# A change to a kernel

A Trainium2 kernel in raw Bass. Each change is traced through the code before it is run; then its result is given, and at the end why.

## The inputs

The reference program's inputs, by name, type and shape:

~~~text
x: float32 [32, 100, 512]
ctx_512: float32 [32, 361, 128]
L0_attn_wq: float32 [512, 16, 128]
L0_attn_wk: float32 [512, 16, 128]
L0_attn_wv: float32 [512, 16, 128]
L0_attn_wo: float32 [16, 128, 512]
L0_attn_q_scale: float32 [128]
L0_attn_k_scale: float32 [128]
L0_xattn_Wq: float32 [512, 512]
L0_xattn_Wkv_expand: float32 [1024, 128]
L0_xattn_Wout: float32 [512, 512]
L0_ffn_Wg: float32 [1408, 512]
L0_ffn_Wu: float32 [1408, 512]
L0_ffn_Wd: float32 [512, 1408]
L0_ffn_Wr: float32 [8, 512]
L0_ffn_Ag: float32 [8, 16, 512]
L0_ffn_Bg: float32 [8, 1408, 16]
L0_ffn_Au: float32 [8, 16, 512]
L0_ffn_Bu: float32 [8, 1408, 16]
L0_ffn_Ad: float32 [8, 16, 1408]
L0_ffn_Bd: float32 [8, 512, 16]
~~~

## The kernel

This version passes the check below. Parts that the changes do not touch are left out, as marked.

~~~python
from contextlib import ExitStack
import numpy as np
import concourse.bass as bass
from concourse import mybir
ALU = mybir.AluOpType
ACT = mybir.ActivationFunctionType
AX = mybir.AxisListType
F32 = mybir.dt.float32
F16 = mybir.dt.float16
BF16 = mybir.dt.bfloat16
P = 128
S = 100
E = 512
KC = E // P
H = 16
D = 128
HG = 4
NHG = H // HG
GB = 5
TILES = 25
# ... lines 21 to 23 left out
ROWS = 112
# ... lines 25 to 29 left out
FC = F // P
NE = 8
R = 16
L = 128
CD = E // H
# ... lines 35 to 37 left out
MEM = 53208
def tiles_of(nb):
    n = -(-nb * S // P)
    assert nb * S % n == 0
    return n, nb * S // n
# ... lines 43 to 58 left out
def decoder_layer(nc, x, wq, wk, wv, wo, q_scale, k_scale, ctxT_in, cwq, cwkv_in, cwo, wg, wu, wd,
                  ag, au, ad, bg, bu, bd, wr, x1, out):
    NB = x.shape[0] // S
    FULL, REST = NB // GB, NB % GB
    NT, TM = tiles_of(GB)
    GS = GB * S
    STEPS, ALL = NHG * NB, NHG * TILES
    assert NB * S == TILES * P and NB == 32
    with ExitStack() as ctx:
# ... lines 68 to 72 left out
        class Cut:
            def __init__(self, at):
                self.at = at
            def __call__(self, shape, dt=F32):
                n = int(np.prod(shape))
                words = n if dt == F32 else (n + 1) // 2
                ap = mem[:, self.at:self.at + words]
                self.at += words
                assert self.at <= MEM, self.at
                if dt != F32:
                    ap = ap.bitcast(dt)
                names = "abcd"[:len(shape)]
                sizes = {k: v for k, v in zip(names, shape)}
                return ap.rearrange(f"p ({' '.join(names)}) -> p {' '.join(names)}", **sizes)
        cut = Cut(0)
        ident = cut([P])
        ident16 = cut([P], BF16)
        mask = cut([HG, S], BF16)
# ... lines 91 to 105 left out
        cut = Cut(w0_at)
# ... lines 107 to 110 left out
        ag_hi, ag_lo = cut([KC, P], F16), cut([KC, P], F16)
        au_hi, au_lo = cut([KC, P], F16), cut([KC, P], F16)
# ... lines 113 to 123 left out
        cut = Cut(stages_at)
# ... lines 125 to 131 left out
        assert cut.at <= w1_at
        cut = Cut(w1_at)
# ... lines 134 to 138 left out
        hb_hi, hb_lo = cut([FC, GS], F16), cut([FC, GS], F16)
        shared_end = cut.at
        coT_hi, coT_lo = cut([KC, GS], F16), cut([KC, GS], F16)
        nrm = Cut(cut.at)([NT, E])
# ... lines 143 to 153 stand in the diff
        spread = Cut(cut.at)([NT, 4, NE, R])
        gb = cut([GS])
        ub = cut([GS])
# ... lines 157 to 160 left out
        tmp = cut([4, GS])
        cut = Cut(a_rest)
        xr = cut([3, E])
        probs = cut([HG, S])
        assert cut.at <= hb_at
        cut = Cut(hb_at)
        stage_b = Cut(cut.at)([2, 2048])
        cut = Cut(cut.at + -cut.at % 8)
        pT = cut([2, 2 * HG, ROWS], F16)
        p_split = cut([2, 2, HG, D], F16)
        assert cut.at <= hb_at + 2048
        cut = Cut(hb_at + 2048)
        xin = cut([3, E])
        cut = Cut(hb_at + 4096)
        cut = Cut(cut.at + -cut.at % 8)
# ... lines 176 to 191 left out
        mx = cut([HG])
        den = cut([HG])
        rden = cut([HG])
        ps = ctx.enter_context(nc.psum_tensor("ps", [P, 8, 512], F32))
        ps_v, ps_s, ps_w, ps_o = (ps[:, b, :] for b in range(4, 8))
        names = ("ident0 ident half scales qks wld0 wld1 whi wlo xin0 xin1 xin2 bst mv var rstd xn lnT xhi "
                 "xlo qp kp sqq sqk ss ms rr qf khi klo qhi qlo qkT0 qkT1 vp ve vb0 vb1 s mx sub exp den rden "
# ... lines 199 to 205 stand in the diff
        block = ctx.enter_context(nc.Block())
        FIRST_STEP = projected_step(0) - 4
        def turned_tile(n):
# ... lines 209 to 251 left out
        def fills_b(n):
            return sum(slot_b(k) == slot_b(n) for k in range(n + 1))
        def before_b(n):
            return max([k for k in range(n) if slot_b(k) == slot_b(n)], default=-1)
        def b_pieces_split(n):
            return [k for k, at in enumerate(B_SPLIT) if at == n]
        def b_pieces_loaded(n):
            return [k for k, at in enumerate(B_SPLIT) if at - 1 == n]
        def over_groups(eng, group):
            with eng.Fori(0, FULL - 1) as g:
                group(g, GB, GB)
            group(FULL - 1, GB, REST)
            if REST:
# ... lines 265 to 278 stand in the diff
            return [t for t in range(nt) if -(-(t + 1) * tm // S) <= nb - 1]
        w_src = [w.rearrange("(c p) n -> p c n", p=P) for w in (wq, wk, wv)]
        wo_src = wo.rearrange("(h d) n -> d h n", d=D)
# ... lines 282 to 285 left out
        def piece(k, hi):
# ... lines 287 to 291 left out
        B_PIECES = []
# ... lines 293 to 321 left out
        def beside_first(b):
            return range(len(B_PIECES))[B_IN_A + 2 * b:B_IN_A + 2 * b + 2]
        LINKS = 18
        @block.sync
        def _(sp):
# ... lines 327 to 337 left out
            def load_piece_b(n):
                src, chunks, width, _ = B_PIECES[n]
# ... lines 340 to 423 left out
            def layer(g, nb, nxt):
                nt, tm = tiles_of(nb)
                t0 = sp.snap(g * GS) if nxt == GB else g * GS
                b0 = sp.snap(g * GB) if nxt == GB else g * GB
                if nxt:
                    ahead, keys = rows_of(x1[GS:, :], t0, nxt), keys_of(b0, nxt, GB)
                    sp.wait_ge(c["v"], g * GB + nb)
                    load_keys(keys, nxt)
                    sp.wait_ge(c["moved"], g + 1)
                    sp.wait_ge(c["yn"], g * 2 * NT + 2 * nt)
                    load_rows(yn, ahead, nxt, "yn_in")
                    sp.wait_ge(c["lnT"], (g + 1) * 2 * NT + tiles_of(nxt)[0])
                    load_rows(yn, ahead, nxt, "y")
                sp.wait_ge(c["add"], g * NT + nt)
                b0 = sp.snap(g * GB) if nxt == GB else g * GB
                sp.dma_start(rows_of(out, b0 * S, nb), y[0:tm, 0:nt, :]).then_inc(c["out"], 16)
# ... lines 440 to 448 left out
        def _(pool):
# ... lines 450 to 452 left out
            pool.affine_select(out=ident[:, :], in_=ident[:, :], compare_op=ALU.not_equal, fill=1.0,
                               base=0, pattern=[[-1, P]], channel_multiplier=1).then_inc(s["ident"], 1)
# ... lines 455 to 459 left out
            pool.affine_select(out=ident16[:, :], in_=ident16[:, :], compare_op=ALU.not_equal,
                               fill=1.0, base=0, pattern=[[-1, P]],
                               channel_multiplier=1).then_inc(c["mask"], 1)
            pool.affine_select(out=mask[0:S, :, :], in_=mask[0:S, :, :], compare_op=ALU.is_ge,
                               fill=-1e30, base=0, pattern=[[0, HG], [-1, S]],
                               channel_multiplier=1).then_inc(c["mask"], 1)
# ... lines 466 to 473 left out
            def norm(n):
                pool.wait_ge(s["rden"], n + 1)
                pool.tensor_tensor(probs[0:S, :, :], probs[0:S, :, :],
                                   rden[0:S, :].unsqueeze(2).to_broadcast([S, HG, S]),
                                   ALU.mult).then_inc(s["norm"], 1)
            def probs_lo(n):
                pool.wait_ge(s["phi"], n + 1)
                pool.tensor_tensor(p_split[0:S, n % 2, 1, :, 0:S], probs[0:S, :, :],
                                   p_split[0:S, n % 2, 0, :, 0:S], ALU.subtract).then_inc(s["plo"], 1)
# ... lines 483 to 500 left out
            def layer(g, nb, nxt):
                gs = nb * S
                for j in range(FC):
                    for i in range(3):
                        if i == 0:
                            pool.wait_ge(c["sg0"], g * FC + j + 1)
                            pool.wait_ge(c["ub"], g * FC + j + 1)
                        else:
                            pool.wait_ge(c["sgs"], g * 2 * FC + 2 * j + i)
                            pool.wait_ge(c["us"], g * 2 * FC + 2 * j + i)
                        if j:
                            pool.wait_ge(c["hlo"], g * 3 * FC + 3 * (j - 1) + i + 1)
                        pool.tensor_tensor(hh[:, i, 0:gs], gate[:, i, 0:gs],
                                           ub[:, 0:gs] if i == 0 else up[:, i - 1, 0:gs],
                                           ALU.mult).then_inc(c["h"], 1)
                    if nxt and j == LN_STATS_CHUNK:
                        nt, tm = tiles_of(nxt)
                        power(0, nt, tm, (g + 1) * (NT + 1) + 1)
                if nxt:
# ... lines 520 to 531 stand in the diff
                    pool.wait_ge(c["out"], g * 16)
                pool.wait_ge(c["x2"], g * NT + nt)
                pool.tensor_tensor(y[0:tm, 0:nt, :], yn[0:tm, 0:nt, :],
                                   one[0:tm, :].unsqueeze(2).to_broadcast([tm, nt, E]),
                                   ALU.mult).then_inc(c["moved"], 1)
            cross_attention(0, GB, 0)
            over_groups(pool, layer)
        @block.scalar
        def _(act):
            def split_hi(k):
                act.wait_ge(s[f"wld{k % 2}"], 16 * (k // 2 + 1))
                if k >= 8:
                    act.wait_ge(s["w"], TILES * (k // 4 - 1))
                act.activation(piece(k, True), stages[:, k % 2, :, :], ACT.Copy,
                               scale=W_SCALE).then_inc(s["whi"], 1)
            def split_b_hi(n):
# ... lines 548 to 551 left out
                elif n == 6:
# ... lines 553 to 559 left out
                elif n == 15:
                    act.wait_ge(s["vp"], ALL)
                    act.wait_ge(s["kp"], ALL)
                else:
                    act.wait_ge(s["w"], ALL)
# ... lines 565 to 570 left out
            def rows_hi(u):
                act.wait_ge(s["lnT"], u + 1)
                act.activation(xT_hi[:, :, u * P:(u + 1) * P],
                               bank("rows", u).rearrange("p (c t) -> p c t", c=KC),
                               ACT.Copy).then_inc(s["xhi"], 1)
# ... lines 576 to 610 left out
            def take_o_hi(n):
# ... lines 612 to 619 left out
                op.then_inc(s["ohi"], 1)
# ... lines 621 to 639 left out
            def row_hi(count, t, tm, bank):
                act.wait_ge(c["lnT"], count + t + 1)
                act.activation(yT_hi[:, :, t * tm:(t + 1) * tm],
                               ps[:, bank, 0:KC * tm].rearrange("p (c t) -> p c t", c=KC),
                               ACT.Copy).then_inc(c["lnhi"], 1)
            def cross_attention(g, nb, last_nb):
# ... lines 646 to 649 left out
                for b in range(nb):
                    act.wait_ge(c["v"], g * GB + b + 1)
                    act.activation(cv[0:S, b, :], ps[0:S, 2 + b % 2, :], ACT.Copy,
                                   scale=CV_SCALE).then_inc(c["ve"], 1)
                if last_nb:
                    act.wait_ge(c["dsum"], g)
                    act.activation(d_hi[:, 0:last_nb * S], tmp[:, 0, 0:last_nb * S],
                                   ACT.Copy).then_inc(c["dhi"], 1)
                for m in range(KC):
                    act.wait_ge(c["qp"], g * KC + m + 1)
# ... lines 660 to 687 stand in the diff
                nt, tm = tiles_of(nb)
                gs = nb * S
                act.wait_ge(c["top"], g + 1)
                act.activation(rt["p"][0:tm, 0:nt, :], rt["p"][0:tm, 0:nt, :],
                               ACT.Exp).then_inc(c["rexp"], 1)
                for k in range(4):
                    act.wait_ge(c["mT"], g * 4 + k + 1)
                    act.activation(msk[:, k, 0:gs], ps[:, 2 + k % 2, 0:gs],
                                   ACT.Copy).then_inc(c["mTe"], 1)
                for i in range(4):
                    act.wait_ge(c["am"], g * 4 + i + 1)
                    act.activation(am_hi[:, i, 0:gs], tmp[:, i, 0:gs], ACT.Copy).then_inc(c["ahi"], 1)
                def half_h(i, jj):
# ... lines 701 to 703 left out
                    act.activation(hb_hi[:, jj, 0:gs] if i == 0 else hs_hi[:, i - 1, 0:gs],
                                   hh[:, i, 0:gs], ACT.Copy).then_inc(c["hhi"], 1)
                for j in range(FC):
                    act.wait_ge(c["base"], g * 2 * FC + 2 * j + 1)
                    if j:
                        act.wait_ge(c["gs"], g * 2 * FC + 2 * j)
                    act.activation(gb[:, 0:gs], ps[:, 0, 0:gs], ACT.Copy).then_inc(c["gb"], 1)
# ... lines 711 to 717 left out
                    act.wait_ge(c["base"], g * 2 * FC + 2 * j + 2)
# ... lines 719 to 731 left out
                else:
                    act.wait_ge(c["dsum"], g + 1)
# ... lines 734 to 737 left out
        def _(dve):
# ... lines 739 to 743 left out
            def split_b_lo(n):
                _, _, _, parts = B_PIECES[n]
                dve.wait_ge(c["whi"], n + 1)
                for hi, lo, a, b in parts:
                    src = stage_b[:, slot_b(n), a:b]
                    if len(hi.shape) == 3:
                        src = src.rearrange("p (c n) -> p c n", c=hi.shape[1])
                    op = dve.scalar_tensor_tensor(out=lo, in0=src, scalar=W_SCALE, in1=hi,
                                                  op0=ALU.mult, op1=ALU.subtract)
                op.then_inc(c["wlo"], 1)
# ... lines 754 to 805 left out
            def subtract_max(n):
                sc = ps_s[0:S, 0:HG * S].rearrange("p (h t) -> p h t", h=HG)
                dve.wait_ge(s["s"], n + 1)
                dve.tensor_reduce(mx[0:S, :], sc, AX.X, ALU.max).then_inc(s["mx"], 1)
# ... lines 810 to 862 left out
            def row_lo(count, t, tm, bank):
                dve.wait_ge(c["lnhi"], count + t + 1)
                dve.tensor_tensor(yT_lo[:, :, t * tm:(t + 1) * tm],
                                  ps[:, bank, 0:KC * tm].rearrange("p (c t) -> p c t", c=KC),
                                  yT_hi[:, :, t * tm:(t + 1) * tm], ALU.subtract).then_inc(c["lnlo"], 1)
# ... lines 868 to 875 left out
            for n in range(FIRST_STEP, STEPS + 3):
# ... lines 877 to 887 left out
                if n == -4:
                    dve.wait_ge(s["scales"], 32)
                    dve.tensor_tensor(qks[:, :], qf[:, 0, :], qf[:, 1, :],
                                      ALU.mult).then_inc(s["qks"], 1)
# ... lines 892 to 906 left out
                for k in b_pieces_split(n):
                    split_b_lo(k)
                for u in projected_at(n):
                    sum_squares(u, 0)
                if n == B_STATS:
                    first_stats(0, GB)
                if n == B_NORM:
                    first_rows(0, GB)
            def add_out(g, t, tm):
# ... lines 916 to 922 stand in the diff
                dve.wait_ge(c["ad"], g * FC + FC)
                for i in range(2):
                    dve.scalar_tensor_tensor(out=tmp[:, i, 0:gs], in0=ps[:, 6 + i, 0:gs],
                                             scalar=LORA / W_SCALE, in1=msk[:, 2 + i, 0:gs],
                                             op0=ALU.mult, op1=ALU.mult).then_inc(c["dt"], 1)
                dve.wait_ge(c["dt"], g * 2 + 2)
                dve.tensor_tensor(tmp[:, 0, 0:gs], tmp[:, 0, 0:gs], tmp[:, 1, 0:gs],
                                  ALU.add).then_inc(c["dsum"], 1)
                dve.wait_ge(c["dhi"], g + 1)
                dve.tensor_tensor(d_lo[:, 0:gs], tmp[:, 0, 0:gs], d_hi[:, 0:gs],
                                  ALU.subtract).then_inc(c["dlo"], 1)
            def cross_attention(g, nb, last_nb):
                nt, tm = tiles_of(nb)
                gs = nb * S
                for t in range(min(nt, 2)):
                    row_lo(g * 2 * NT, t, tm, t)
                for m in range(KC):
                    dve.wait_ge(c["ck"], g * KC + m + 1)
                    dve.tensor_copy(ckT[:, m, 0:gs], ps[:, 2 + m, 0:gs]).then_inc(c["cke"], 1)
                for t in range(2, nt):
# ... lines 943 to 972 stand in the diff
                                             scalar=1 / (CV_SCALE * W_SCALE), in1=yn[0:tm, t, :],
                                             op0=ALU.mult, op1=ALU.add).then_inc(c["x2"], 1)
                    dve.wait_ge(c["x2"], g * NT + t + 1)
# ... lines 976 to 1016 stand in the diff
                dve.wait_ge(c["rl"], g + 1)
                chain = [g * LINKS]
                def link(ins):
# ... lines 1020 to 1022 left out
                def wide(name):
                    return col[name][0:tm, 0:nt].unsqueeze(2).to_broadcast([tm, nt, NE])
                dve.wait_ge(c["rank"], NE)
                lg, p, a, z = (rt[n][0:tm, 0:nt, :] for n in "lpab")
                link(dve.tensor_scalar(lg, ps[0:tm, 6, 0:nt * NE].rearrange("p (t e) -> p t e", e=NE),
                                       1 / (X_SCALE * W_SCALE), None, ALU.mult))
                link(dve.tensor_reduce(col["m"][0:tm, 0:nt], lg, AX.X, ALU.max))
                dve.tensor_tensor(p, lg, wide("m"), ALU.subtract).then_inc(c["top"], 1)
# ... lines 1031 to 1034 left out
                for k, w in enumerate(("w1", "w2")):
# ... lines 1036 to 1039 left out
                    link(dve.tensor_tensor(sel[k][0:tm, 0:nt, :], a, wide("m"), ALU.is_equal))
                    link(dve.tensor_tensor(sel[2 + k][0:tm, 0:nt, :], sel[k][0:tm, 0:nt, :], wide(w),
                                           ALU.mult))
                    if k == 0:
                        link(dve.scalar_tensor_tensor(out=p, in0=sel[0][0:tm, 0:nt, :], scalar=-2.0,
                                                      in1=p, op0=ALU.mult, op1=ALU.add))
                for k in range(4):
                    dve.tensor_copy(spread[0:tm, 0:nt, k, :, :],
                                    sel[k][0:tm, 0:nt, :].unsqueeze(3).to_broadcast([tm, nt, NE, R])
                                    ).then_inc(c["spread"], 1)
                for i in range(4):
                    if i == 0:
                        dve.wait_ge(c["mTe"], g * 4 + 4)
                        dve.wait_ge(c["a"], g * 2 + 2)
                    dve.scalar_tensor_tensor(out=tmp[:, i, 0:gs], in0=ps[:, 4 + i // 2, 0:gs],
                                             scalar=X_SCALE * LORA / (X_SCALE * W_SCALE),
                                             in1=msk[:, i % 2, 0:gs], op0=ALU.mult,
                                             op1=ALU.mult).then_inc(c["am"], 1)
                for i in range(4):
                    dve.wait_ge(c["ahi"], g * 4 + i + 1)
                    dve.tensor_tensor(am_lo[:, i, 0:gs], tmp[:, i, 0:gs], am_hi[:, i, 0:gs],
                                      ALU.subtract).then_inc(c["alo"], 1)
                def lo_h(i, j):
# ... lines 1063 to 1065 left out
                    dve.tensor_tensor(lo, hh[:, i, 0:gs], hi, ALU.subtract).then_inc(c["hlo"], 1)
                for j in range(FC):
# ... lines 1068 to 1070 left out
                    for i in (1, 2):
# ... lines 1072 to 1075 left out
                        dve.tensor_tensor(gate[:, i, 0:gs], ps[:, 2 * i, 0:gs], gb[:, 0:gs],
                                          ALU.add).then_inc(c["gs"], 1)
                        dve.wait_ge(c["ub"], g * FC + j + 1)
                        dve.scalar_tensor_tensor(out=up[:, i - 1, 0:gs], in0=ps[:, 2 * i + 1, 0:gs],
                                                 scalar=H_SCALE / (X_SCALE * W_SCALE),
                                                 in1=ub[:, 0:gs], op0=ALU.mult,
                                                 op1=ALU.add).then_inc(c["us"], 1)
# ... lines 1083 to 1099 left out
        def _(pe):
            pe.wait_ge(s["ident"], 1)
            def three(out_ap, pairs):
                mm = None
                for i, (ah, al, bh, bl) in enumerate(pairs):
                    pe.matmul(out_ap, ah, bh, start=(i == 0), stop=False)
                    pe.matmul(out_ap, ah, bl, start=False, stop=False)
                    mm = pe.matmul(out_ap, al, bh, start=False, stop=(i == len(pairs) - 1))
# ... lines 1108 to 1112 left out
            def turn_rows(u):
                pe.wait_ge(s["xn"], u + 1)
                bank_free("rows", u)
                for e in range(KC):
                    mm = pe.transpose(bank("rows", u)[:, e * P:(e + 1) * P], xin[:, u % 3, e * P:(e + 1) * P],
# ... lines 1118 to 1130 left out
            def scores(n):
                hg, b = divmod(n, NB)
                u, first = hg * TILES + (b * S + S - 1) // P, hg * TILES + b * S // P
                at = first % SLOTS * P + b * S % P
                for k in (u - 1, u):
                    if k >= 0:
                        pe.wait_ge(s[f"qkT{k % 2}"], turned(k))
                if n:
                    pe.wait_ge(s["sub"], n)
                for h in range(HG):
                    q_hi, q_lo, k_hi, k_lo = (qkT[:, i * HG + h, at:at + S] for i in range(4))
                    mm = three(ps_s[0:S, h * S:(h + 1) * S], [(q_hi, q_lo, k_hi, k_lo)])
                mm.then_inc(s["s"], 1)
# ... lines 1144 to 1154 left out
            def mix_values(n):
# ... lines 1156 to 1163 left out
                for h in range(HG):
                    a, b = h * D, (h + 1) * D
                    mm = three(ps_o[:, h * S:(h + 1) * S],
                               [(v[0:S, n % 3, 0, a:b], v[0:S, n % 3, 1, a:b],
                                 pT[0:S, n % 2, h, 0:S], pT[0:S, n % 2, HG + h, 0:S])])
                mm.then_inc(s["o"], 1)
            def project_wo(w):
# ... lines 1171 to 1173 left out
                pe.wait_ge(s["olo"], hg * NB + (t * P + P - 1) // S + 1)
                if w:
                    pe.wait_ge(s["add"], w)
# ... lines 1177 to 1192 left out
            pe.wait_ge(s["add"], ALL)
            pe.wait_ge(c["wlo"], B_FIRST)
            pe.wait_ge(c["wkv"], 16)
            pe.wait_ge(c["mask"], 5)
            def turn_row(count, src, t, tm, bank):
                pe.wait_ge(c["yn"], count + t + 1)
                for e in range(KC):
                    mm = pe.transpose(ps[:, bank, e * tm:(e + 1) * tm],
                                      src[0:tm, t, e * P:(e + 1) * P], ident[0:tm, 0:tm])
                mm.then_inc(c["lnT"], 1)
            def chunks(w):
                return [w[:, e, :] for e in range(KC)]
            def wide(out_ap, w_hi, w_lo, a, b, gs):
                return three(out_ap, [(w_hi[e][:, a:b], w_lo[e][:, a:b],
                                       yT_hi[:, e, 0:gs], yT_lo[:, e, 0:gs]) for e in range(KC)])
            def project_out(g, piece, tm):
# ... lines 1209 to 1223 stand in the diff
                pe.wait_ge(c["hlo"], g * 3 * FC + 3 * j + 3)
                for i in range(2):
                    pe.matmul(ps[:, 6 + i, 0:gs], ad_hi[:, j, :], hs_hi[:, i, 0:gs],
# ... lines 1227 to 1229 left out
                    mm = pe.matmul(ps[:, 6 + i, 0:gs], ad_lo[:, j, :], hs_hi[:, i, 0:gs],
                                   start=False, stop=(j == FC - 1))
                mm.then_inc(c["ad"], 1)
            def cross_attention(g, nb, last_nb):
                nt, tm = tiles_of(nb)
                gs = nb * S
                made = [0]
                def some_out(n):
                    for _ in range(n if last_nb else 0):
                        project_out(g - 1, made[0], tiles_of(last_nb)[1])
                        made[0] += 1
# ... lines 1241 to 1250 left out
                for m in range(KC):
                    pe.matmul(ps[:, 2 + m, 0:gs], cwkv[:, m * P:(m + 1) * P], ctxT[:, 0:gs],
                              start=True, stop=True).then_inc(c["ck"], 1)
                if last_nb:
                    down_factors(g - 1, last_nb * S, FC - 1)
                for t in range(2, nt):
                    pe.wait_ge(c["lnlo"], g * 2 * NT + t - 1)
                    turn_row(g * 2 * NT, yn, t, tm, t % 2)
                for b in range(nb):
                    if b < 2:
                        pe.wait_ge(c["cke"], g * KC + b + 1)
                    else:
                        pe.wait_ge(c["ve"], g * GB + b - 1)
                    pe.matmul(ps[0:S, 2 + b % 2, :], ctxT[:, b * S:(b + 1) * S], cwkv[:, E:2 * E],
                              start=True, stop=True).then_inc(c["v"], 1)
                pe.wait_ge(c["lnlo"], g * 2 * NT + nt)
                for m in range(KC):
                    if m == 2:
# ... lines 1269 to 1337 stand in the diff
                        (yT_hi[:, e, t * tm:(t + 1) * tm], yT_lo[:, e, t * tm:(t + 1) * tm],
                         wr_hi[:, e, :], wr_lo[:, e, :]) for e in range(KC)])
                mm.then_inc(c["rl"], 1)
                wide(ps[:, 4, 0:gs], chunks(ag_hi), chunks(ag_lo), 0, P, gs).then_inc(c["a"], 1)
                wide(ps[:, 5, 0:gs], chunks(au_hi), chunks(au_lo), 0, P, gs).then_inc(c["a"], 1)
                if last_nb:
                    pe.wait_ge(c["add"], (g - 1) * NT + tiles_of(last_nb)[0])
            def layer(g, nb, nxt):
                nt, tm = tiles_of(nb)
                gs = nb * S
                for k in range(4):
                    pe.wait_ge(c["spread"], g * 4 + k + 1)
                    if k >= 2:
                        pe.wait_ge(c["mTe"], g * 4 + k - 1)
                    for t in range(nt):
                        mm = pe.transpose(ps[:, 2 + k % 2, t * tm:(t + 1) * tm],
                                          spread[0:tm, t, k, :, :].rearrange("p e r -> p (e r)"),
                                          ident[0:tm, 0:tm])
                    mm.then_inc(c["mT"], 1)
                for j in range(FC):
# ... lines 1358 to 1361 left out
                    wide(ps[:, 0, 0:gs], wg_hi, wg_lo, f0, f1, gs).then_inc(c["base"], 1)
                    if j:
                        pe.wait_ge(c["ub"], g * FC + j)
                    wide(ps[:, 1, 0:gs], wu_hi, wu_lo, f0, f1, gs).then_inc(c["base"], 1)
# ... lines 1366 to 1426 left out
~~~

## The check

Each version is built for the chip and then run in the instruction-level simulator with its race detector on. The run must end, and the outputs must be finite and agree with the reference within bounds. A version can fail by a data race, a semaphore race, a deadlock, NaN or inf, wrong values, a read of memory that it has not written, or a refusal by the build. The simulator fills memory that was never written with NaN and refuses most reads of bytes that still belong to an earlier tile.

## Change 1, to the kernel above

~~~diff
--- before.py
+++ after.py
@@ -143,11 +143,13 @@
         qpT = cut([KC, GS])
         ckT = cut([KC, GS])
         cv = cut([GB, E])
-        cprobs = cut([4, HG, S])
         cpT = cut([4, HG, S])
-        cmx = cut([4, HG])
-        cden = cut([4, HG])
-        crden = cut([4, HG])
+        co, cden_r = cut([KC, S]), cut([KC, S])
+        mxT = cut([S])
+        cut = Cut(MEM - 560)
+        minus = cut([HG, S])
+        ones = cut([CD])
+        mxs = cut([4, CD])
         cut = Cut(shared_end)
         am_hi, am_lo = cut([4, GS], F16), cut([4, GS], F16)
         msk = cut([4, GS])
@@ -199,7 +201,7 @@
                  "norm phi plo pz pT0 pT1 vlo o ohi olo w xr0 xr1 xr2 add st0 st1 st2")
         s = {n: sem("s_" + n) for n in names.split()}
         names = ("wld0 wld1 whi wlo wkv mask rank y yn_in ctx out bst mv var rstd yn lnT lnhi lnlo "
-                 "qp qpe ck cke v ve sc mx sub exp den rden norm pT pTe pv ohi olo w x2 "
+                 "qp qpe ck cke v ve const sc mx mxT mxe st exp causal pv rden co ohi olo w x2 "
                  "rl top rexp chain spread mT mTe a am ahi alo base gb sg0 ub lora gs us sgs "
                  "h hhi hlo ad dt dsum dhi dlo yp add moved")
         c = {n: sem("c_" + n) for n in names.split()}
@@ -265,14 +267,19 @@
                 group(FULL, REST, 0)
         LN_STATS_CHUNK, LN_ROWS_CHUNK = FC - 5, FC - 4
         OUT_PIECES = NT * (FC + 1)
-        OUT_AT, OUT_AFTER = {}, (6, 6)
+        OUT_FIRST, OUT_AT, OUT_AFTER = 4, {}, {}
+        OUT_AT[GB] = [[4, 1, 3]] + [[3, 1, 3]] * (GB - 2) + [[3, 1, 0]]
+        OUT_AT[REST] = [[8, 2, 5]] + [[6, 1, 5]] * (REST - 2) + [[8, 2, 0]]
         for nb in (GB, REST):
-            n = (OUT_PIECES - sum(OUT_AFTER)) // (nb + 1) // 6
-            OUT_AT[nb] = [[0, 0, 0, 0, 6 * n]] + [[n, n, n, n, 2 * n]] * (nb - 1) + [[n, n, n, 0, 3 * n]]
-            assert sum(map(sum, OUT_AT[nb])) + sum(OUT_AFTER) == OUT_PIECES
+            rest = OUT_PIECES - OUT_FIRST - sum(map(sum, OUT_AT[nb]))
+            OUT_AFTER[nb] = (rest - rest // 2, rest // 2)
         def out_tiles_at(b, nb, last_nb):
-            done = [sum(map(sum, OUT_AT[nb][:n])) // (FC + 1) for n in (max(b - 1, 0), b)]
-            return range(*done) if last_nb else range(0)
+            made = [OUT_FIRST + sum(map(sum, OUT_AT[nb][:n])) + sum(OUT_AT[nb][n][:2])
+                    for n in range(nb)] + [OUT_PIECES - OUT_AFTER[nb][1], OUT_PIECES]
+            done = [0] + [n // (FC + 1) for n in made]
+            return range(done[b], done[b + 1]) if last_nb else range(0)
+        def out_bank(t):
+            return (7, 4)[t % 2]
         QP_BANKS = (0, 1, 4, 5)
         def early_tiles(nb):
             nt, tm = tiles_of(nb)
@@ -520,12 +527,24 @@
                     cross_attention(g + 1, nxt, nb)
             def cross_attention(g, nb, last_nb):
                 nt, tm = tiles_of(nb)
+                if not last_nb:
+                    pool.wait_ge(s["add"], ALL)
+                pool.memset(ones[0:S, :], 1.0).then_inc(c["const"], 1)
+                pool.memset(mxs[0:S, :, :], 0.0).then_inc(c["const"], 1)
+                pool.memset(minus[:, :, :], 0.0).then_inc(c["const"], 1)
+                for i in range(4):
+                    pool.wait_ge(c["const"], g * 7 + 3 + i)
+                    pool.affine_select(out=minus[:, :, :], in_=minus[:, :, :],
+                                       compare_op=ALU.not_equal, fill=-1.0, base=-i * CD,
+                                       pattern=[[-1, HG], [0, S]],
+                                       channel_multiplier=1).then_inc(c["const"], 1)
                 for b in range(nb):
                     for i in range(4):
-                        pool.wait_ge(c["rden"], g * 4 * GB + 4 * b + i + 1)
-                        pool.tensor_tensor(cprobs[0:S, i, :, :], cprobs[0:S, i, :, :],
-                                           crden[0:S, i, :].unsqueeze(2).to_broadcast([S, HG, S]),
-                                           ALU.mult).then_inc(c["norm"], 1)
+                        pool.wait_ge(c["exp"], g * 4 * GB + 4 * b + i + 1)
+                        pool.affine_select(out=cpT[0:S, i, :, :], in_=cpT[0:S, i, :, :],
+                                           compare_op=ALU.is_ge, fill=0.0, base=0,
+                                           pattern=[[0, HG], [1, S]],
+                                           channel_multiplier=-1).then_inc(c["causal"], 1)
                 for t in range(nt):
                     power(t, t + 1, tm, g * (NT + 1) + t + 2)
                 if last_nb:
@@ -660,28 +679,22 @@
                     act.activation(qpT[:, m, 0:gs], ps[:, QP_BANKS[m], 0:gs], ACT.Copy,
                                    scale=float(CD) ** -0.5 / (X_SCALE * W_SCALE)
                                    ).then_inc(c["qpe"], 1)
-                for b in range(nb + 1):
-                    for i in range(4):
-                        if b:
-                            r = 4 * (b - 1) + i
-                            act.wait_ge(c["pT"], g * 4 * GB + r + 1)
-                            if b >= 2:
-                                act.wait_ge(c["pv"], g * 4 * GB + 4 * (b - 1))
-                            act.activation(cpT[0:S, i, :, :],
-                                           ps[0:S, 4 + i % 2, 0:HG * S].rearrange(
-                                               "p (h t) -> p h t", h=HG),
-                                           ACT.Copy).then_inc(c["pTe"], 1)
-                        if b < nb:
-                            act.wait_ge(c["sub"], g * 4 * GB + 4 * b + i + 1)
-                            act.activation(cprobs[0:S, i, :, :], cprobs[0:S, i, :, :],
-                                           ACT.Exp).then_inc(c["exp"], 1)
+                def take_o(b):
+                    act.wait_ge(c["co"], g * GB + b + 1)
+                    act.activation(coT_hi[:, :, b * S:(b + 1) * S], co[:, :, :],
+                                   ACT.Copy).then_inc(c["ohi"], 1)
+                for b in range(nb):
                     for n in (beside_first(b) if not last_nb else []):
                         split_b_hi(n)
                     if b:
-                        act.wait_ge(c["pv"], g * 4 * GB + 4 * b)
-                        act.activation(coT_hi[:, :, (b - 1) * S:b * S],
-                                       ps[:, 6, 0:KC * S].rearrange("p (c t) -> p c t", c=KC),
-                                       ACT.Copy).then_inc(c["ohi"], 1)
+                        act.wait_ge(c["pv"], g * GB + b)
+                        take_o(b - 1)
+                    for i in range(4):
+                        act.wait_ge(c["st"], g * 4 * GB + 4 * b + i + 1)
+                        act.activation(cpT[0:S, i, :, :],
+                                       ps[0:S, i, 0:HG * S].rearrange("p (h t) -> p h t", h=HG),
+                                       ACT.Exp).then_inc(c["exp"], 1)
+                take_o(nb - 1)
                 for t in range(nt):
                     row_hi(g * 2 * NT + nt, t, tm, t)
             def layer(g, nb, nxt):
@@ -916,7 +929,7 @@
                 if t == 0:
                     dve.wait_ge(c["moved"], g + 1)
                 dve.wait_ge(c["yp"], g * NT + t + 1)
-                dve.scalar_tensor_tensor(out=y[0:tm, t, :], in0=ps[0:tm, 7, :],
+                dve.scalar_tensor_tensor(out=y[0:tm, t, :], in0=ps[0:tm, out_bank(t), :],
                                          scalar=1 / (H_SCALE * W_SCALE), in1=y[0:tm, t, :],
                                          op0=ALU.mult, op1=ALU.add).then_inc(c["add"], 1)
             def sum_down(g, gs):
@@ -943,30 +956,35 @@
                     row_lo(g * 2 * NT, t, tm, t % 2)
                 if last_nb:
                     sum_down(g - 1, last_nb * S)
+                def largest_scores(b, i):
+                    n = g * 4 * GB + 4 * b + i
+                    if b and i == 0:
+                        dve.wait_ge(c["mxT"], g * GB + b)
+                    dve.wait_ge(c["sc"], n + 1)
+                    dve.tensor_reduce(mxs[0:S, i, 0:HG],
+                                      ps[0:S, i, 0:HG * S].rearrange("p (h t) -> p h t", h=HG),
+                                      AX.X, ALU.max).then_inc(c["mx"], 1)
+                def take_largest(b):
+                    dve.wait_ge(c["mxT"], g * GB + b + 1)
+                    if b:
+                        dve.wait_ge(c["st"], g * 4 * GB + 4 * b)
+                    dve.tensor_copy(mxT[:, :], ps[:, 5, KC * S:(KC + 1) * S]).then_inc(c["mxe"], 1)
+                def divide(b):
+                    dve.wait_ge(c["pv"], g * GB + b + 1)
+                    if b:
+                        dve.wait_ge(c["olo"], g * GB + b)
+                    dve.reciprocal(cden_r[:, :, :],
+                                   ps[:, 5, 0:KC * S].rearrange("p (c t) -> p c t", c=KC)
+                                   ).then_inc(c["rden"], 1)
+                    dve.wait_ge(c["rden"], g * GB + b + 1)
+                    dve.tensor_tensor(co[:, :, :],
+                                      ps[:, 6, 0:KC * S].rearrange("p (c t) -> p c t", c=KC),
+                                      cden_r[:, :, :], ALU.mult).then_inc(c["co"], 1)
                 def take_o(b):
                     dve.wait_ge(c["ohi"], g * GB + b + 1)
-                    dve.tensor_tensor(coT_lo[:, :, b * S:(b + 1) * S],
-                                      ps[:, 6, 0:KC * S].rearrange("p (c t) -> p c t", c=KC),
+                    dve.tensor_tensor(coT_lo[:, :, b * S:(b + 1) * S], co[:, :, :],
                                       coT_hi[:, :, b * S:(b + 1) * S],
                                       ALU.subtract).then_inc(c["olo"], 1)
-                def shift_scores(b, i):
-                    n = g * 4 * GB + 4 * b + i
-                    sc = ps[0:S, i, 0:HG * S].rearrange("p (h t) -> p h t", h=HG)
-                    dve.wait_ge(c["sc"], n + 1)
-                    dve.tensor_reduce(cmx[0:S, i, :], sc, AX.X, ALU.max).then_inc(c["mx"], 1)
-                    if b:
-                        dve.wait_ge(c["pT"], n - 3)
-                    dve.wait_ge(c["mx"], n + 1)
-                    dve.tensor_tensor(cprobs[0:S, i, :, :], sc,
-                                      cmx[0:S, i, :].unsqueeze(2).to_broadcast([S, HG, S]),
-                                      ALU.subtract).then_inc(c["sub"], 1)
-                def sum_probs(b, i):
-                    n = g * 4 * GB + 4 * b + i
-                    dve.wait_ge(c["exp"], n + 1)
-                    dve.tensor_reduce(cden[0:S, i, :], cprobs[0:S, i, :, :], AX.X,
-                                      ALU.add).then_inc(c["den"], 1)
-                    dve.wait_ge(c["den"], n + 1)
-                    dve.reciprocal(crden[0:S, i, :], cden[0:S, i, :]).then_inc(c["rden"], 1)
                 def add_residual(t):
                     dve.wait_ge(c["w"], g * NT + t + 1)
                     dve.scalar_tensor_tensor(out=yn[0:tm, t, :], in0=ps[0:tm, t, :],
@@ -976,41 +994,44 @@
                     row_stats(g * 2 * NT + nt + t, t, t + 1, tm)
                 def norm(t):
                     norm_row(nrm, t, tm, g * (NT + 1) + t + 2)
-                early = early_tiles(nb)
-                for b in range(nb + 1):
+                def some_out(b):
                     for t in out_tiles_at(b, nb, last_nb):
                         add_out(g - 1, t, tiles_of(last_nb)[1])
-                    if b < nb:
-                        for i in range(4):
-                            shift_scores(b, i)
-                            if i:
-                                sum_probs(b, i - 1)
-                        sum_probs(b, 3)
-                        for n in (beside_first(b) if not last_nb else []):
-                            split_b_lo(n)
-                    else:
-                        dve.wait_ge(c["y"], g * 16 + 16)
-                        for k, t in enumerate(early):
-                            add_residual(t)
-                            if k == 1:
-                                norm(early[0])
+                early = early_tiles(nb)
+                dve.wait_ge(c["const"], g * 7 + 7)
+                for b in range(nb):
+                    for i in range(4):
+                        largest_scores(b, i)
+                    take_largest(b)
+                    if b:
+                        divide(b - 1)
+                    some_out(b)
                     if b:
                         take_o(b - 1)
-                for t in out_tiles_at(nb + 1, nb, last_nb):
-                    add_out(g - 1, t, tiles_of(last_nb)[1])
-                for t in early[len(early) > 1:]:
+                    for n in (beside_first(b) if not last_nb else []):
+                        split_b_lo(n)
+                dve.wait_ge(c["y"], g * 16 + 16)
+                for t in early[:2]:
+                    add_residual(t)
+                norm(early[0])
+                divide(nb - 1)
+                take_o(nb - 1)
+                for t in early[1:2]:
+                    norm(t)
+                for t in early[2:]:
+                    add_residual(t)
+                for t in early[:2]:
+                    row_lo(g * 2 * NT + nt, t, tm, t)
+                for t in early[2:]:
                     norm(t)
                 for t in range(len(early), nt):
                     add_residual(t)
-                for t in early:
-                    if t < 2:
-                        row_lo(g * 2 * NT + nt, t, tm, t)
+                some_out(nb)
                 for t in range(len(early), nt):
                     norm(t)
                 for t in range(min(2, len(early)), nt):
                     row_lo(g * 2 * NT + nt, t, tm, t)
-                if last_nb:
-                    add_out(g - 1, tiles_of(last_nb)[0] - 1, tiles_of(last_nb)[1])
+                some_out(nb + 1)
             def layer(g, nb, nxt):
                 nt, tm = tiles_of(nb)
                 gs = nb * S
@@ -1209,15 +1230,17 @@
                 t, j = divmod(piece, FC + 1)
                 a, b = t * tm, (t + 1) * tm
                 if piece == 0:
+                    pe.wait_ge(c["dsum"], g + 1)
+                if piece == FC:
                     pe.wait_ge(c["dlo"], g + 1)
-                elif j == 0:
-                    pe.wait_ge(c["add"], g * NT + t)
+                if j == 0 and t >= 2:
+                    pe.wait_ge(c["add"], g * NT + t - 1)
                 h_hi, h_lo, w_hi, w_lo = ((hb_hi[:, j, a:b], hb_lo[:, j, a:b], wd_hi[:, j, :],
                                            wd_lo[:, j, :]) if j < FC else
                                           (d_hi[:, a:b], d_lo[:, a:b], bd_hi[:, :], bd_lo[:, :]))
-                pe.matmul(ps[0:tm, 7, :], h_hi, w_hi, start=(j == 0), stop=False)
-                pe.matmul(ps[0:tm, 7, :], h_hi, w_lo, start=False, stop=False)
-                mm = pe.matmul(ps[0:tm, 7, :], h_lo, w_hi, start=False, stop=(j == FC))
+                pe.matmul(ps[0:tm, out_bank(t), :], h_hi, w_hi, start=(j == 0), stop=False)
+                pe.matmul(ps[0:tm, out_bank(t), :], h_hi, w_lo, start=False, stop=False)
+                mm = pe.matmul(ps[0:tm, out_bank(t), :], h_lo, w_hi, start=False, stop=(j == FC))
                 if j == FC:
                     mm.then_inc(c["yp"], 1)
             def down_factors(g, gs, j):
@@ -1269,69 +1292,93 @@
                         pe.wait_ge(c["cke"], g * KC + KC)
                     wide(ps[:, QP_BANKS[m], 0:gs], chunks(cwq_hi), chunks(cwq_lo), m * P, (m + 1) * P, gs
                          ).then_inc(c["qp"], 1)
+                some_out(OUT_FIRST)
                 pe.wait_ge(c["ve"], g * GB + nb)
                 pe.wait_ge(c["cke"], g * KC + KC)
                 pe.wait_ge(c["qpe"], g * KC + KC)
+                def scores(b):
+                    for i in range(4):
+                        if b:
+                            pe.wait_ge(c["exp"], g * 4 * GB + 4 * (b - 1) + i + 1)
+                        pe.matmul(ps[0:S, i, 0:HG * S], ident16[0:S, 0:S],
+                                  mask[0:S, :, :].rearrange("p h k -> p (h k)"),
+                                  start=True, stop=False)
+                    for m in range(KC):
+                        for i in range(4):
+                            r0 = i * CD
+                            mm = pe.matmul(ps[0:S, i, m * S:(m + 1) * S],
+                                           qpT[r0:r0 + CD, m, b * S:(b + 1) * S],
+                                           ckT[r0:r0 + CD, m, b * S:(b + 1) * S],
+                                           start=False, stop=(m == KC - 1))
+                            if m == KC - 1:
+                                mm.then_inc(c["sc"], 1)
+                def largest(b):
+                    pe.wait_ge(c["mx"], g * 4 * GB + 4 * b + 4)
+                    pe.transpose(ps[:, 5, KC * S:(KC + 1) * S],
+                                 mxs[0:S, :, :].rearrange("p i k -> p (i k)"),
+                                 ident[0:S, 0:S]).then_inc(c["mxT"], 1)
+                def shifted_scores(b):
+                    pe.wait_ge(c["mxe"], g * GB + b + 1)
+                    for m in range(KC):
+                        for i in range(4):
+                            r0 = i * CD
+                            pe.matmul(ps[0:S, i, m * S:(m + 1) * S],
+                                      ckT[r0:r0 + CD, m, b * S:(b + 1) * S],
+                                      qpT[r0:r0 + CD, m, b * S:(b + 1) * S],
+                                      start=True, stop=False)
+                        for i in range(4):
+                            r0 = i * CD
+                            mm = pe.matmul(ps[0:S, i, m * S:(m + 1) * S],
+                                           minus[r0:r0 + CD, m, :], mxT[r0:r0 + CD, :],
+                                           start=False, stop=True)
+                            if m == KC - 1:
+                                mm.then_inc(c["st"], 1)
                 def mix(b):
-                    pe.wait_ge(c["pTe"], g * 4 * GB + 4 * b)
-                    if b >= 2:
-                        pe.wait_ge(c["olo"], g * GB + b - 1)
+                    pe.wait_ge(c["causal"], g * 4 * GB + 4 * b + 4)
+                    if b:
+                        pe.wait_ge(c["co"], g * GB + b)
                     for m in range(KC):
                         for i in range(4):
                             h = 4 * m + i
-                            mm = pe.matmul(ps[i * CD:(i + 1) * CD, 6, m * S:(m + 1) * S],
-                                           cv[0:S, b - 1, h * CD:(h + 1) * CD], cpT[0:S, i, m, :],
+                            pe.matmul(ps[i * CD:(i + 1) * CD, 6, m * S:(m + 1) * S],
+                                      cv[0:S, b, h * CD:(h + 1) * CD], cpT[0:S, i, m, :],
+                                      start=True, stop=True)
+                    for m in range(KC):
+                        for i in range(4):
+                            mm = pe.matmul(ps[i * CD:(i + 1) * CD, 5, m * S:(m + 1) * S],
+                                           ones[0:S, :], cpT[0:S, i, m, :],
                                            start=True, stop=True)
-                            if m == KC - 1:
-                                mm.then_inc(c["pv"], 1)
+                    mm.then_inc(c["pv"], 1)
                 def project(t):
+                    pe.wait_ge(c["exp"], g * 4 * GB + 4 * (nb - 1) + t + 1)
                     pe.wait_ge(c["olo"], g * GB + -(-(t + 1) * tm // S))
                     three(ps[0:tm, t, :], [
                         (coT_hi[:, e, t * tm:(t + 1) * tm], coT_lo[:, e, t * tm:(t + 1) * tm],
                          cwo_hi[:, e, :], cwo_lo[:, e, :]) for e in range(KC)]).then_inc(c["w"], 1)
                 early = early_tiles(nb)
-                for b in range(nb + 1):
-                    if b < nb:
-                        for i in range(4):
-                            if b:
-                                pe.wait_ge(c["sub"], g * 4 * GB + 4 * (b - 1) + i + 1)
-                            pe.matmul(ps[0:S, i, 0:HG * S], ident16[0:S, 0:S],
-                                      mask[0:S, :, :].rearrange("p h k -> p (h k)"),
-                                      start=True, stop=False)
-                        for m in range(KC):
-                            for i in range(4):
-                                r0 = i * CD
-                                mm = pe.matmul(ps[0:S, i, m * S:(m + 1) * S],
-                                               qpT[r0:r0 + CD, m, b * S:(b + 1) * S],
-                                               ckT[r0:r0 + CD, m, b * S:(b + 1) * S],
-                                               start=False, stop=(m == KC - 1))
-                                if m == KC - 1:
-                                    mm.then_inc(c["sc"], 1)
-                    for i in range(4):
-                        if b:
-                            pe.wait_ge(c["norm"], g * 4 * GB + 4 * (b - 1) + i + 1)
-                            if i >= 2:
-                                pe.wait_ge(c["pTe"], g * 4 * GB + 4 * (b - 1) + i - 1)
-                            for m in range(KC):
-                                mm = pe.transpose(ps[0:S, 4 + i % 2, m * S:(m + 1) * S],
-                                                  cprobs[0:S, i, m, :], ident[0:S, 0:S])
-                            mm.then_inc(c["pT"], 1)
-                            if b == nb and 1 <= i <= len(early):
-                                if i == 1:
-                                    pe.wait_ge(c["sub"], g * 4 * GB + 4 * nb)
-                                project(early[i - 1])
-                        some_out(OUT_AT[nb][b][i])
+                for b in range(nb):
+                    scores(b)
                     if b:
-                        mix(b)
-                    some_out(OUT_AT[nb][b][4])
+                        mix(b - 1)
+                    some_out(OUT_AT[nb][b][0])
+                    largest(b)
+                    some_out(OUT_AT[nb][b][1])
+                    shifted_scores(b)
+                    some_out(OUT_AT[nb][b][2])
                 for t in early[:2]:
-                    turn_row(g * 2 * NT + nt, nrm, t, tm, t)
+                    project(t)
+                mix(nb - 1)
+                for t in early[2:]:
+                    project(t)
+                turn_row(g * 2 * NT + nt, nrm, 0, tm, 0)
                 for t in range(len(early), nt):
                     project(t)
-                some_out(OUT_AFTER[0])
+                for t in early[1:2]:
+                    turn_row(g * 2 * NT + nt, nrm, t, tm, t)
+                some_out(OUT_AFTER[nb][0])
                 for t in range(min(2, len(early)), nt):
                     turn_row(g * 2 * NT + nt, nrm, t, tm, t)
-                some_out(OUT_AFTER[1])
+                some_out(OUT_AFTER[nb][1])
                 pe.wait_ge(c["lnlo"], g * 2 * NT + 2 * nt)
                 for t in range(nt):
                     mm = three(ps[0:tm, 6, t * NE:(t + 1) * NE], [
~~~

### Trace

1. The diff, in order.
 - Buffers: `cprobs`, `cmx`, `cden`, `crden` go. `co`, `cden_r`, `mxT` follow `cpT`, and `minus`, `ones`, `mxs` sit at `MEM - 560`.
 - Semaphores: `const mxT mxe st causal co` come; `sub den norm pT pTe` go.
 - Output-piece tables: `OUT_FIRST`, `OUT_AT`, `OUT_AFTER`, and `out_bank(t)` = 7 or 4 (formerly always 7).
 - Pool: constants and causal selects replace the norm.
 - ACT: `Exp` goes from PSUM banks 0 to 3 into `cpT`; `take_o` reads `co`.
 - DVE `add_out`: reads `out_bank(t)`.
 - DVE cross attention: maxima, `take_largest`, `divide`, new tail order.
 - PE `project_out`: waits on `dsum`, `dlo`, `add`; writes banks 7 and 4.
 - PE cross attention: `scores`, `largest` (bank 5), `shifted_scores`, `mix` (banks 6 and 5), new tail.

2. Space. From `shared_end`: `coT` 2000 words, `qpT` 2000, `ckT` 2000, `cv` 2560, `cpT` 1600, `co` 400, `cden_r` 400, `mxT` 100, so 11060. The old layout was 2000+2000+2000+2560+1600+1600+48 = 11808 and had to be at most `MEM`, so `MEM - 560` is at least `shared_end` + 11248, above 11060. The three constants take 400+32+128 = 560 words and end exactly at `MEM`; the assert allows equality.

3. Do the constants overwrite a live `tmp`? `tmp` is 2000 words ending at or below `MEM`, so rows 0 and 1, which `sum_down` writes, end at or below `MEM - 1000`. Rows 2 and 3 are read by `am_lo`. DVE does that before its `us` increments, for which Pool has waited before it reaches the memsets. For the first group Pool waits for `s["add"]` to reach `ALL`. No overlap in time remains.

4. Arithmetic. `minus` becomes -1 where p - 32i - h = 0, so partition 32i+m carries head m. The transpose of `mxs[0:S, :, :]` (100 by 128) puts the maximum for (i, k) on partition 32i+k. `shifted_scores` thus gives K·Q minus the maximum of column q, as [k, q]. The select keeps q - k >= 0. The `ones` matmul repeats each denominator over 32 partitions, matching the bank 6 layout. Future scores may exceed the maximum, but overflow would need a gap near 88, and the select replaces those entries with 0.

5. Do the interleaved groups in `shifted_scores` clear one another's bits? For m, bank i gets a `start=True` matmul and then its `minus` matmul before m+1 starts. The Trainium skill's PSUM page says a start clears the bits of the whole bank but not the data. Slice m is already complete, so its sum stands. Both matmuls of a pair use row tile 32i, and the four row tiles go to four different banks.

6. Loop waits, b = 0, 1, last. `scores(1)` waits for `exp` of b = 0. `mix(0)` waits for `causal` 4. `largest(1)` waits for `mx` 8. `take_largest(1)` waits for `mxT` 2 and `st` 4. `divide(0)` waits for `pv` 1. ACT waits for `pv` before overwriting `cpT`. `mix(b)` waits for `co` = g·5+b, which covers the DVE reads of banks 5 and 6. DVE rewrites `mxs` only after the previous `mxT`. Bank 5 columns 400 to 499 and 0 to 399 are each read before PE returns. No cycle appears: `divide(b-1)` needs only PE work already issued.

7. Pool constants: 3 memsets and 4 selects make 7 increments per group; the selects wait for 3, 4, 5, 6 plus 7g, and DVE waits for 7g+7. PE sees `minus` and `ones` after `mxe`, which follows that DVE wait. The order is carried through.

8. Output pieces. The removed assert makes 4(FC+1) = 36n+12, so FC = 11 for n = 1, a value assumed here: 48 pieces, 12 per tile. For nb = 5, `OUT_AT` sums to 8+21+4 = 33, leaving 11, so `OUT_AFTER` is (6, 5). `made` is 9, 16, 23, 30, 37, 43, 48; tiles finished are 0, 1, 1, 2, 3, 3, 4. DVE adds tile 0 at b = 1, tile 1 at b = 3, tile 2 at b = 4, tile 3 in `some_out(nb + 1)`. For nb = 2 `made` is 14, 29, 39, 48, so tile 3 is again last.

9. Reuse of banks 7 and 4 among tiles: piece 24 (tile 2) waits for `add` to cover tile 0, and piece 36 (tile 3) for tile 1. Both adds are already reachable on DVE. Tile 1 first writes bank 4 after the `qpe` wait, so the query projection there has been read. Piece 0 on bank 7 waits for `dsum`, which follows the DVE reads of banks 6 and 7. These close.

10. Who uses bank 4 after tile 3? Tile 3 is odd, so `out_bank(3)` = 4. The PE tail issues `some_out(OUT_AFTER[nb][1])`, which ends tile 3 and raises `yp`. It then runs `pe.wait_ge(c["lnlo"], g * 2 * NT + 2 * nt)`, the router matmuls into bank 6, and `wide(ps[:, 4, 0:gs], chunks(ag_hi), chunks(ag_lo), 0, P, gs)` into bank 4. Only after that comes `pe.wait_ge(c["add"], (g - 1) * NT + tiles_of(last_nb)[0])`.

11. Does `lnlo` cover the DVE read? The DVE tail ends with `row_lo(...)` for the last tiles and then `some_out(nb + 1)`, which is `add_out(g - 1, 3, ...)` reading `ps[0:tm, out_bank(t), :]`, bank 4. The last `lnlo` increment comes from the `row_lo` before it. With g = 1, nb = 5, PE passes at `lnlo` = 16 while `add` may still be 3. The router matmuls wait for nothing from that add, so the bank 4 write and the DVE read are unordered.

12. Before the change every tile used bank 7, which neither the router nor `ag`/`au` touches, so the late `add` wait sufficed. The PSUM page of the Trainium skill says a TensorE write and a VectorE read of one bank and quadrant collide, and nothing arbitrates. Here the bytes themselves also overlap. This arises in every cross attention with `last_nb` set, for nb 5 and 2.

13. Weighing. Attention data flow, space, counts and piece order close. The open place is bank 4: tile 3's sum read by `add_out` against the `ag` matmuls, with the covering `add` wait placed after them. The lack of ordering is fixed by the code on every schedule, so the race detector should report it before any values are compared.

Verdict before the run: it fails with a data race (chance of passing: 4 in 100).

### Result

The version failed with a data race.

~~~text
PsumBankConflict: PSUM bank conflict (core 0): PE WRITE(ps) and the earlier DVE READ(ps) both use PSUM bank 4, partitions 0-31, and nothing orders them: the earlier instruction is DVE instruction #2651 and engine PE is only synchronized with DVE instructions through #2650.
Prior Instruction I-13303 : DVE TensorScalarPtr wait:S[c_yp]>=R[DVE_tmp_12651] out=[dt.float32@mem_set+35169:[[53208, 125], [1, 512]]] in=[dt.float32@ps_set+2048:[[4096, 125], [1, 512]], 0.001953125, dt.float32@mem_set+35169:[[53208, 125], [1, 512]]] op0=AluOpType.mult reverse0=False op1=AluOpType.add reverse1=False apply_transpose=False is_tensor_scalar_addr=False is_scalar_tensor_tensor=True is_tensor_tensor_scan=False negate_second_output=False  update:S[c_add]++1
Current Instruction I-26088 :  PE Matmult out=[dt.float32@ps_set+2048:[[4096, 128], [1, 500]]] in=[dt.float16@mem_set+63266:[[106416, 128], [1, 500]], dt.float16@mem_set+11106:[[106416, 128], [1, 128]]] start_tensor_calc=True stop_tensor_calc=False tile_size=(128, 128) tile_position=(0, 0) 
~~~

## Trying a fix

Steps 10 and 11 found it: DVE #2651 is `add_out` of tile 3 reading bank 4, the PE write is the `ag_hi` matmul, and `lnlo` orders only through #2650. The existing `add` wait must precede that matmul; moving it keeps both output banks.

~~~diff
--- before.py
+++ after.py
@@ -1386,8 +1386,8 @@
                          wr_hi[:, e, :], wr_lo[:, e, :]) for e in range(KC)])
                 mm.then_inc(c["rl"], 1)
+                if last_nb:
+                    pe.wait_ge(c["add"], (g - 1) * NT + tiles_of(last_nb)[0])
                 wide(ps[:, 4, 0:gs], chunks(ag_hi), chunks(ag_lo), 0, P, gs).then_inc(c["a"], 1)
                 wide(ps[:, 5, 0:gs], chunks(au_hi), chunks(au_lo), 0, P, gs).then_inc(c["a"], 1)
-                if last_nb:
-                    pe.wait_ge(c["add"], (g - 1) * NT + tiles_of(last_nb)[0])
             def layer(g, nb, nxt):
                 nt, tm = tiles_of(nb)
~~~

The last `add` of the previous group now precedes the bank 4 write. No cycle arises: `add_out` of tile 3 needs `yp`, which PE raised earlier, and DVE waits for `rl` only after that add. Counts and space stay as they were. The remaining risk is a second fault that this one hid, in the REST group or in the left-out final output code, which also uses `out_bank`. Chance of passing: 85 in 100.

The patched version passed the check.

The run confirms that the moved `add` wait orders tile 3's read before the bank 4 write; the patched version was not run on a chip. The patch cures the fault and keeps both banks. The `au` matmuls in bank 5 now wait too, though the add never touches that bank. The forecast guessed at left-out lines in saying that the final output code uses `out_bank`.

## Why change 1 failed

The deciding rule is that of the Trainium skill's PSUM page: a TensorE write and a VectorE access to one bank and quadrant need an order, and the hardware supplies none. Before the change, bank 7 kept the last sum away from `ag` and `au`, so a wait behind both sufficed. On a chip a collision raises an error and mostly spoils the read; the matmul could also overwrite the sum before it is read.

The trace in hindsight. The forecast was right, and steps 10 and 11 decided it.

Step 8 assumed FC = 11, a value on left-out lines. That tile 3 is in bank 4 and comes last fits the message's bank, which tile 1 shares, and its DVE read one instruction past those that PE is synchronized with. The patched version leaves the piece tables and the constants' addresses as the change set them, and it passed the check with them.

To carry over. When an accumulator moves to another PSUM bank or gains one, find the next writer of that bank after the last tile and check that its wait covers the last read, because a wait that sufficed for the old bank may stand too late.
